# A change to a kernel

A Trainium2 kernel in Tile. Each change is traced through the code before it is run; then its result is given, and at the end why.

## The inputs

The reference program's inputs, by name, type and shape:

~~~text
L0_attn_x: float32 [4, 1024, 256]
L0_attn_Wq_down: float32 [256, 1024]
L0_attn_Wk_down: float32 [256, 1024]
L0_attn_Wv_down: float32 [256, 1024]
L0_attn_Wq_up_c: float32 [64, 8]
L0_attn_Wq_up_e: float32 [64, 8]
L0_attn_Wk_up_c: float32 [64, 8]
L0_attn_Wk_up_e: float32 [64, 8]
L0_attn_Wv_up: float32 [64, 16]
L0_attn_Wc: float32 [256, 256]
L0_ffn_router_w: float32 [8, 256]
L0_ffn_router_b: float32 [8]
L0_ffn_temperature: float32 [1]
L0_ffn_wg: float32 [8, 256, 512]
L0_ffn_wp: float32 [8, 256, 512]
L0_ffn_wo: float32 [8, 512, 256]
~~~

## The kernel

This version passes the check below. Parts that the changes do not touch are left out, as marked.

~~~python
import math
from contextlib import ExitStack
import concourse.bass as bass
import concourse.tile as tile
from concourse import mybir
from concourse.masks import make_identity
from concourse._compat import with_exitstack
F32 = mybir.dt.float32
F32R = mybir.dt.float32r
BF16 = mybir.dt.bfloat16
I32 = mybir.dt.int32
AF = mybir.ActivationFunctionType
ALU = mybir.AluOpType
AX = mybir.AxisListType
N_MX, N_ST, N_BG = (3,2,2)
R_BUFS, X1_BUFS, PT_BUFS, SIDE, SCAT = (1,2,3,0.035,0.07)
EO = 6
SIDE3 = 0.2
BUD3 = ((8,0,8,0),(4,4,8,8))
YB = 2
XG = 2
SCAT3 = 0.4
DZ = 3
HB = 6
SURE = 3
NMX = 1
NDV = 2
HOLE = (0,8)
PR = (200,0,0)
LEAD = 44
PSUM = bass.MemoryType.PSUM
DRAM = bass.MemoryType.DRAM
P = 128
EPS_LN = 1e-5
EPS_GATE = 1e-8
MASKED = -1e30
SINKHORN_ITERS = 3
# ... lines 38 to 54 left out
):
    nc = tc.nc
    B, T, C = x_in.shape
    DH = ups_in.shape[2] // 2
    DHE = DH // 2
    H = C // DH
    E, _, FF = wg_in.shape
    NB = T // P
    CC = C // P
    HG = 4
    NG = H // HG
    QC = 512
    NQC = T // QC
    BPQ = QC // P
    VW = DH + 1
    SLOT = 32
    NROW = 6 * DH
    NFC = FF // P
    scale = 1.0 / math.sqrt(DH)
    BT = B * T
    ER = 512
    SR = 256
    REGION = BT + SR
    NOVER = (2 * BT - 4 * ER + 2 * (SR - 1)) // SR
    NLIST = (E - 1) * REGION + 2 * ER + NOVER * SR
    NLIST += -NLIST % P
    const = ctx.enter_context(tc.tile_pool(name="const", bufs=1))
    sinkp = ctx.enter_context(tc.tile_pool(name="sinkp", bufs=2))
    small = ctx.enter_context(tc.tile_pool(name="small", bufs=4))
    ps_mx = ctx.enter_context(tc.tile_pool(name="ps_mx", bufs=N_MX, space=PSUM))
    ps_st = ctx.enter_context(tc.tile_pool(name="ps_st", bufs=N_ST, space=PSUM))
    ps_bg = ctx.enter_context(tc.tile_pool(name="ps_bg", bufs=N_BG, space=PSUM))
    ps_ac = ctx.enter_context(tc.tile_pool(name="ps_ac", bufs=1, space=PSUM))
    dram = ctx.enter_context(tc.tile_pool(name="dram", bufs=1, space=DRAM))
    work = ctx.enter_context(tc.tile_pool(name="work", bufs=1))
    actx = ctx.enter_context(ExitStack())
    attn = actx.enter_context(tc.tile_pool(name="attn", bufs=1, side="right"))
    exps = actx.enter_context(tc.tile_pool(name="exps", bufs=PT_BUFS, side="right"))
    pctx = ctx.enter_context(ExitStack())
    proj = pctx.enter_context(tc.tile_pool(name="proj", bufs=1))
    def mx_tile(name):
        return ps_mx.tile([P, QC], F32, tag="mx", name=name)
    def bg_tile(name):
        return ps_bg.tile([P, QC], F32, tag="bg", name=name)
    def st_tile(name):
        return ps_st.tile([P, QC], F32, tag="st", name=name)
    turn = [0]
    def any_tile(name):
        turn[0] += 1
        return (mx_tile, bg_tile, mx_tile, st_tile, bg_tile, mx_tile, st_tile)[turn[0] % 7](name)
    nc.scalar.preload_act_table_set("natural_log_exp_and_others")
    NST = 3
    qs = [attn.tile([P, NQC, HG, QC], BF16, name=f"qs{i}") for i in range(NST)]
    ks = [attn.tile([P, NQC, HG, QC], BF16, name=f"ks{i}") for i in range(NST)]
    va = [attn.tile([P, NB, H * VW + SLOT - VW], F32, name=f"va{i}") for i in range(2)]
# ... lines 110 to 112 left out
    ups = small.tile([P, 3, 2 * DH], F32, tag="up", name="ups", bufs=1)
# ... lines 114 to 116 left out
    def load_x(b, half):
        t = proj.tile([P, CC, QC], F32, tag="x_half", name=f"xh{b}_{half}")
        nc.sync.dma_start(
            out=t, in_=x_t[b, :, half * QC : (half + 1) * QC].rearrange("(c p) t -> p c t", p=P)
        )
        x_half[b, half] = t
    load_x(0, 0)
    nc.sync.dma_start(out=down[1], in_=downs[1])
    rope = proj.tile([P, 4, T], F32, name="rope")
    for half in range(NQC):
        cols = slice(half * QC, (half + 1) * QC)
        nc.sync.dma_start(out=rope[:, :, cols], in_=rope_in[:, :, cols].rearrange("k p t -> p k t"))
        if half == 0:
            nc.sync.dma_start(out=down[2], in_=downs[2])
    ident = const.tile([P, P], F32, name="ident")
    make_identity(nc, ident)
    mask = const.tile([P, QC], F32, name="mask")
    nc.gpsimd.memset(mask, 0.0)
    nc.gpsimd.affine_select(
        out=mask[:, QC - P :], in_=mask[:, QC - P :], pattern=[[-1, P]], compare_op=ALU.is_ge,
        fill=MASKED, base=0, channel_multiplier=1,
    )
    reach = const.tile([P, P], F32, name="reach")
    nc.gpsimd.memset(reach, -MASKED)
    nc.gpsimd.affine_select(
        out=reach, in_=reach, pattern=[[1, P]], compare_op=ALU.is_ge, fill=0.0, base=0, channel_multiplier=-1,
    )
    neg_half = const.tile([P, BPQ], F32, name="neg_half")
    nc.gpsimd.memset(neg_half, -0.5)
    for i in range(NST):
        nc.gpsimd.memset(ks[i][NROW : NROW + 2], 1.0)
    for t in va:
        nc.gpsimd.memset(t, 1.0)
    wqk_h = proj.tile([P, CC, 4 * P], F32R, name="wqk_h")
    wqk_l = proj.tile([P, CC, 4 * P], F32R, name="wqk_l")
    wv_h = proj.tile([P, CC, C], F32R, name="wv_h")
    wv_l = proj.tile([P, CC, C], F32R, name="wv_l")
    wc_sb = const.tile([P, CC, C], F32, name="wc_sb")
    rwT = const.tile([P, CC, E], F32, name="rwT")
    rb_sb = const.tile([P, E], F32, name="rb_sb")
    rtemp = const.tile([P, 1], F32, name="rtemp")
    def split(hi, lo, src, sub=None):
        nc.scalar.copy(hi, src)
        (sub or nc.vector).tensor_tensor(lo, src, hi.bitcast(F32), ALU.subtract)
    def mm3(ps, terms):
        n = len(terms)
        for i, (sh, sl, mh, ml) in enumerate(terms):
            nc.tensor.matmul(ps, lhsT=sh, rhs=mh, start=(i == 0), stop=False)
            nc.tensor.matmul(ps, lhsT=sh, rhs=ml, start=False, stop=False)
            nc.tensor.matmul(ps, lhsT=sl, rhs=mh, start=False, stop=(i == n - 1))
    for n in range(3):
# ... lines 168 to 174 left out
        wT = proj.tile([P, QC], F32, tag="r", name=f"wT{n}", bufs=R_BUFS)
# ... lines 176 to 193 left out
    WAIT = -1.0
    attended = {}
    parts = {}
    def project(b, half, tile_):
        if half == 0:
            parts[b] = dram.tile([2, NQC, 3, DH, H, QC], BF16, name=f"parts{b}", tag="parts", bufs=2)
# ... lines 200 to 202 left out
        cols = slice(half * QC, (half + 1) * QC)
        lean = nc.gpsimd if b else nc.vector
        hi = proj.tile([P, CC, QC], F32R, tag="xT_h", name=f"xT_h{n}")
        lo = proj.tile([P, CC, QC], F32R, tag="xT_l", name=f"xT_l{n}")
# ... lines 207 to 209 left out
        if half + 1 < NQC or b + 1 < B:
            load_x(b + (half + 1) // NQC, (half + 1) % NQC)
        def chunk(k):
            ps = tile_(f"qk_ps{n}_{k}")
            cut = slice(k * P, (k + 1) * P)
            mm3(ps, [(wqk_h[:, c, cut], wqk_l[:, c, cut], hi[:, c], lo[:, c]) for c in range(CC)])
            return ps
        def store(k, src, sub, rows):
            lv = proj.tile([P, 3, QC], BF16, tag=f"lv{k}", name=f"lv{n}_{k}")
            nc.scalar.copy(lv[:, 0], src)
            r = proj.tile([P, QC], F32, tag="r", name=f"r{n}_{k}", bufs=R_BUFS)
            sub.tensor_tensor(r, src, lv[:, 0], ALU.subtract)
            nc.scalar.copy(lv[:, 1], r)
            lean.tensor_tensor(lv[:, 2], r, lv[:, 1], ALU.subtract)
            at = 0
            for qk, row, m in rows:
                (nc.gpsimd if b else nc.sync).dma_start(
                    out=pd[qk, half, :, row : row + m].rearrange("k d h t -> (d h) k t"),
                    in_=lv[at : at + m * H],
                )
                at += m * H
        for qk in range(2):
            store(2 + qk, chunk(2 + qk), nc.vector, [(qk, 0, DHE)])
            yield 1.3
        pair = []
        for o in range(2):
            pair.append(chunk(o))
            yield 1.3
        for o in range(2):
            t1 = proj.tile([P, QC], F32, tag="t1", name=f"t1_{n}_{o}", bufs=R_BUFS)
            nc.vector.tensor_tensor(t1, pair[o], rope[:, 2 * o, cols], ALU.mult)
            t2 = proj.tile([P, QC], F32, tag="t2", name=f"t2_{n}_{o}", bufs=R_BUFS)
            nc.vector.tensor_tensor(t2, pair[1 - o], rope[:, 2 * o + 1, cols], ALU.mult)
            lean.tensor_tensor(t1, t1, t2, ALU.add)
            store(o, t1, lean, [(qk, DHE + o * DHE // 2, DHE // 2) for qk in range(2)])
            yield 0.2
        while b >= 2 and not attended.get(b - 2):
            yield WAIT
        dst = va[b % 2][:, half * BPQ : (half + 1) * BPQ, : H * VW]
        for i in range(0, BPQ, 2):
            ps = tile_(f"v_ps{n}_{i}")
            for j in range(2):
                tok = slice((i + j) * P, (i + j + 1) * P)
                mm3(
                    ps[:, j * C : (j + 1) * C],
                    [(hi[:, c, tok], lo[:, c, tok], wv_h[:, c], wv_l[:, c]) for c in range(CC)],
                )
            for j in range(2):
                nc.scalar.copy(
                    dst[:, i + j].rearrange("p (h d) -> p h d", d=VW)[:, :, :DH],
                    ps[:, j * C : (j + 1) * C].rearrange("p (h d) -> p h d", d=DH),
                )
            yield 1.3
    units = [(b, (g,), tuple(range(NQC))) for b in range(B - 1) for g in range(NG)]
    units += [(B - 1, (g, g + 1), (0,)) for g in range(0, NG, 2)]
    units += [(B - 1, (g,), (qc,)) for qc in range(1, NQC) for g in range(NG)]
    def stack(unit, g):
        b, gs, qcs = unit
        i = units.index(unit) % NST
        def of(tiles, h, half):
            return tiles[i][:, gs.index(g) if qcs == (0,) else half, h]
        return (lambda h, half: of(qs, h, half)), (lambda h, half: of(ks, h, half))
    queued = [None]
    def load_stack(unit, halves=None):
        b, gs, qcs = unit
        i = units.index(unit) % NST
        for gi, g in enumerate(gs):
            heads = slice(g * HG, (g + 1) * HG)
            for c, qk_parts in enumerate(((0, 0), (0, 1), (0, 2), (1, 0), (1, 1), (2, 0))):
                for qk, tiles in enumerate((qs, ks)):
                    wanted = halves or (range(qcs[-1] + 1) if qk else qcs)
                    f0, f1 = wanted[0], wanted[-1] + 1
                    s0 = gi if qcs == (0,) else f0
                    rows = tiles[i][:NROW].rearrange("(d c) f h t -> d c f (h t)", c=6)
                    queued[0] = nc.sync.dma_start(
                        out=rows[:, c, s0 : s0 + f1 - f0],
                        in_=parts[b][qk, f0:f1, qk_parts[qk], :, heads].rearrange("f d h t -> d f (h t)"),
                    )
    def row_max(unit):
        b, gs, qcs = unit
        for g, half in [(g, qc) for g in gs for qc in qcs]:
            q, k = stack(unit, g)
            n = f"{b}_{g}_{half}"
            mx = work.tile([P, NQC, HG * BPQ], F32, tag="mx", name=f"mx{n}", bufs=2)
            for h in range(HG):
                for t in range(BPQ):
                    t0 = half * QC + t * P
                    for k0 in range(0, t0 + P, QC):
                        w = min(t0 + P - k0, QC)
                        ps = mx_tile(f"s{n}_{h}_{t}_{k0}")
                        nc.tensor.matmul(
                            ps[:, :w], lhsT=q(h, half)[:NROW, t * P : (t + 1) * P], rhs=k(h, k0 // QC)[:NROW, :w],
                            start=True, stop=True,
                        )
                        m = mx[:, k0 // QC, h * BPQ + t : h * BPQ + t + 1]
                        if k0 < half * QC:
                            nc.vector.tensor_reduce(m, ps, AX.X, ALU.max)
                        else:
                            dump = work.tile([P, QC], BF16, tag="dump", name=f"d{n}_{h}_{t}", bufs=2)
                            nc.vector.tensor_tensor_reduce(
                                out=dump[:, :w], in0=ps[:, :w], in1=mask[:, QC - w :],
                                scale=1.0, scalar=MASKED, op0=ALU.add, op1=ALU.max, accum_out=m,
                            )
                        yield
            for j in range(1, half + 1):
                nc.vector.tensor_tensor(mx[:, 0], mx[:, 0], mx[:, j], ALU.max)
            R = HG * BPQ
            tp = mx_tile(f"mxT{n}")
            nc.tensor.transpose(tp[:R, :P], mx[:, 0], ident)
            nm = work.tile([R, 2, P], BF16, tag="nm", name=f"nm{n}", bufs=2)
            nc.scalar.activation(nm[:, 0], tp[:R, :P], AF.Copy, scale=-1.0)
            nc.vector.scalar_tensor_tensor(nm[:, 1], tp[:R, :P], -1.0, nm[:, 0], ALU.mult, ALU.subtract)
            i = units.index(unit) % NST
            at = gs.index(g) if qcs == (0,) else half
            for j in range(2):
                nc.scalar.dma_start(
                    out=qs[i][NROW + j : NROW + j + 1, at].rearrange("o h t -> o (h t)"), in_=nm[:, j]
                )
            yield 0
# ... lines 329 to 332 left out
    def in_turn(ins):
        if diagonal[0] is not None:
            tc.add_manual_dep(
                ins.ins, diagonal[0].ins.name,
                mybir.DependencyInfo(mybir.DependencyClass.NoSync, mybir.DependencyReason.SCHED_ONLY),
                reason="the attention goes first",
            )
    def attend(unit):
        b, gs, qcs = unit
        for g in gs:
            if qcs == (0,):
                y = late_pool[0].tile([P, QC], F32, name=f"yT{b}_{g}_0")
            else:
                y = work.tile([P, T], F32, tag=f"yT{g}", name=f"yT{b}_{g}", bufs=2 if g == 0 else 1)
# ... lines 347 to 350 left out
        def values(g, qc, kb, lo, pT):
            nkb = (qc + 1) * BPQ
            if kb == 0:
                acc[g, qc] = ps_ac.tile([P, QC], F32, tag="ac", name=f"y{b}_{g}_{qc}")
            for h in (HG - 1, *range(HG - 1)):
                at = (g * HG + h) * VW
                nc.tensor.matmul(
                    acc[g, qc][SLOT * h : SLOT * (h + 1), lo:], lhsT=va[b % 2][:, kb, at : at + SLOT],
                    rhs=pT[:, h, lo:], start=(kb == 0), stop=(kb == nkb - 1),
                )
            if kb == nkb - 1:
                nc.scalar.copy(yT[b, g, qc], acc[g, qc])
        for g, qc in [(g, qc) for g in gs for qc in qcs]:
            q, k = stack(unit, g)
            for kb in range((qc + 1) * BPQ):
                lo = max(0, kb * P - qc * QC)
                n = f"{b}_{g}_{qc}_{kb}"
                pT = exps.tile([P, HG, QC], F32, tag="pT", name=f"pT{n}")
                late = unit in units[len(units) - NMX :]
                w = QC - lo
                m = QC // w if w < 3 * P else 1
                for h in range(HG):
                    if h % m == 0:
                        st = (mx_tile if late and h // m % 2 else st_tile)(f"sT{n}_{h}")
                    nc.tensor.matmul(
                        st[:, h % m * w : (h % m + 1) * w],
                        lhsT=k(h, kb // BPQ)[: NROW + 2, kb % BPQ * P : (kb % BPQ + 1) * P],
                        rhs=q(h, qc)[: NROW + 2, lo:], start=True, stop=True,
                    )
                    if h % m == m - 1:
                        nc.scalar.activation(
                            pT[:, h + 1 - m : h + 1, lo:], st[:, : m * w].rearrange("p (h t) -> p h t", t=w),
                            AF.Exp, scale=scale,
                        )
                    yield
                if kb >= qc * BPQ:
                    block = pT[:, :, lo : lo + P]
                    if unit in units[len(units) - NDV :]:
                        nc.vector.tensor_tensor(
                            block, block, reach.unsqueeze(1).to_broadcast([P, HG, P]), ALU.min
                        )
                    else:
                        diagonal[0] = nc.gpsimd.affine_select(
                            out=block, in_=block, pattern=[[0, HG], [1, P]], compare_op=ALU.is_ge,
# ... lines 395 to 403 left out
    pairs = dram.tile([NLIST, 4], I32, name="pairs")
    results = dram.tile([BT + ER, C], F32, name="results")
    x1_rows = dram.tile([BT, C], F32, name="x1_rows")
    rank = const.tile([P, E], F32, name="rank")
    base = const.tile([P, E], F32, name="base")
    floor = const.tile([P, E], F32, name="floor")
# ... lines 410 to 413 left out
    ones = const.tile([P, P], F32, name="ones")
    nc.gpsimd.memset(ones, 1.0)
    ones_b = const.tile([P, P], BF16, name="ones_b")
    nc.gpsimd.memset(ones_b, 1.0)
    before = const.tile([P, P], BF16, name="before")
# ... lines 419 to 423 left out
    slot_i = const.tile([1, NOVER], I32, name="slot_i")
    nc.gpsimd.iota(slot_i, pattern=[[1, NOVER]], base=0, channel_multiplier=0)
    slot_no = const.tile([1, NOVER], F32, name="slot_no")
    nc.gpsimd.tensor_copy(slot_no, slot_i)
    def prepare():
# ... lines 429 to 431 left out
        PER = NLIST // P
        no_pair = exps.tile([P, HG * QC], F32, tag="pT", name="no_pair")
        no_pair = no_pair[:, : 4 * PER].bitcast(I32).rearrange("p (n w) -> p n w", w=4)
        nc.gpsimd.iota(no_pair[:, :, 3], pattern=[[1, PER]], base=0, channel_multiplier=PER)
        nc.vector.tensor_single_scalar(no_pair[:, :, 0], no_pair[:, :, 3], ER - 1, ALU.bitwise_and)
        nc.vector.tensor_single_scalar(no_pair[:, :, 1], no_pair[:, :, 0], BT, ALU.bitwise_or)
        nc.vector.memset(no_pair[:, :, 2:4], 0)
        nc.gpsimd.dma_start(out=pairs.rearrange("(p n) w -> p n w", p=P), in_=no_pair)
        nc.gpsimd.dma_start(
            out=results[BT:].rearrange("(n p) c -> p n c", p=P),
            in_=mask[:, :C].unsqueeze(1).to_broadcast([P, ER // P, C]),
        )
        nc.sync.dma_start(out=rwT, in_=router_w.rearrange("(c p) e -> p c e", p=P))
        nc.sync.dma_start(out=rb_sb, in_=router_b.partition_broadcast(P))
        nc.sync.dma_start(out=rtemp, in_=temperature.partition_broadcast(P))
        nc.vector.tensor_scalar_max(rtemp, rtemp, 0.1)
# ... lines 448 to 450 left out
    def layernorm(x, n):
        mv = small.tile([P, BPQ, 2], F32, tag="mv", name=f"mv_{n}", bufs=2)
        for i in range(BPQ):
            st = small.tile([P, 6], F32, tag="bnst", name=f"bnst_{n}_{i}")
            nc.vector.bn_stats(st, x[:, i, :])
            nc.vector.bn_aggr(mv[:, i, :], st)
        rstd = small.tile([P, BPQ], F32, tag="rstd", name=f"rstd_{n}", bufs=2)
        nc.gpsimd.tensor_scalar_add(rstd, mv[:, :, 1], EPS_LN)
# ... lines 459 to 463 left out
    no_deps = {}
    def apart(what, kind, ins, others):
        seen = no_deps.setdefault(what, {})
        for o in others:
            for i in seen.get(o, ()):
                tc.declare_no_dep(ins.ins, i, reason="they touch rows of their own")
        seen.setdefault(kind, []).append(ins.ins)
    logits = {}
    def early_pool():
        return tc.tile_pool(name="early", bufs=1, reuse_waits="tile")
    def ffn_pool():
        return tc.tile_pool(name="ffn", bufs=1, side="right", reuse_waits="tile")
    def finish(b, halves=range(NQC), alone=False):
        if b not in logits:
            logits[b] = sinkp.tile([P, NB, E], F32, tag="lg", name=f"lg{b}")
        lg = logits[b]
        for half in halves:
            n = f"{b}_{half}"
            x1 = work.tile([P, BPQ, C], F32, tag="x1", name=f"x1_{n}", bufs=X1_BUFS)
            with tc.issue_after(queued[0].ins):
                nc.sync.dma_start(
                    out=x1, in_=x_in[b, half * QC : (half + 1) * QC].rearrange("(n p) c -> p n c", p=P)
                )
            yns, zTs, pos, xTs, rts = {}, {}, {}, {}, {}
            def own_tile(name):
                turn[0] += 1
                if alone and turn[0] % 3 == 0:
                    return ps_ac.tile([P, QC], F32, tag="ac", name=name)
                return bg_tile(name)
            def f_normal(i):
                tp = (any_tile if alone else bg_tile)(f"yt_ps{n}_{i}")
                for g in range(NG):
                    nc.tensor.transpose(
                        tp[:, g * P : (g + 1) * P], yT[b, g, half][:, i * P : (i + 1) * P], ident
                    )
                yv = tp.rearrange("p (h s) -> p h s", s=SLOT)
                rec = small.tile([P, H], F32, tag="rec", name=f"rec{n}_{i}")
                nc.vector.reciprocal(rec, yv[:, :, DH])
                yn = yns[i] = work.tile([P, H, DH], F32, tag="yn", name=f"yn{n}_{i}", bufs=YB)
                nc.vector.tensor_tensor(
                    yn, yv[:, :, :DH], rec.unsqueeze(2).to_broadcast([P, H, DH]), ALU.mult
                )
            def f_turn(i, src, of, name):
                if i % 2 == 0:
                    of[i // 2] = own_tile(f"{name}_ps{n}_{i}")
                tp = of[i // 2][:, i % 2 * C : (i % 2 + 1) * C]
                for c in range(CC):
                    nc.tensor.transpose(tp[:, c * P : (c + 1) * P], src[:, c * P : (c + 1) * P], ident)
                pool, bufs = (early, BPQ) if alone else (work, YB)
                zT = zTs[i] = pool.tile([P, CC, P], F32, tag="zT", name=f"{name}{n}_{i}", bufs=bufs)
                nc.scalar.copy(zT, tp.rearrange("p (c n) -> p c n", c=CC))
            def f_out(i):
                if i % 2 == 0:
                    pos[i // 2] = own_tile(f"po{n}_{i}")
                po = pos[i // 2][:, i % 2 * C : (i % 2 + 1) * C]
                for c in range(CC):
                    nc.tensor.matmul(
                        po, lhsT=zTs[i][:, c, :], rhs=wc_sb[:, c, :], start=(c == 0), stop=(c == CC - 1)
                    )
                nc.vector.tensor_tensor(x1[:, i, :], x1[:, i, :], po, ALU.add)
            def f_score(i):
                if not rts:
                    rts[0] = own_tile(f"rt{n}")
                for c in range(CC):
                    nc.tensor.matmul(
                        rts[0][:, i * E : (i + 1) * E], lhsT=zTs[i][:, c, :], rhs=rwT[:, c, :],
                        start=(c == 0), stop=(c == CC - 1),
                    )
            wide = BPQ if alone else 2
            for i0 in range(0, BPQ, wide):
                for i in range(i0, i0 + wide):
# ... lines 535 to 543 left out
            r0 = b * T + half * QC
            store = nc.sync if alone else nc.gpsimd
            ins = store.dma_start(
                out=x1_rows[r0 : r0 + QC].rearrange("(n p) c -> p n c", p=P), in_=x1
            )
            own = store.dma_start(
                out=results[r0 : r0 + QC].rearrange("(n p) c -> p n c", p=P), in_=x1
            )
            if b == B - 1:
                apart("x1", "last", ins, ("early",))
                apart("results", "last", own, ("early",))
            yield 0.1
            for i0 in range(0, BPQ, wide):
# ... lines 557 to 559 left out
                for i in range(i0, i0 + wide):
                    f_score(i)
                    yield 0.3
            dst = lg[:, half * BPQ : (half + 1) * BPQ, :]
            nc.vector.tensor_tensor(
                dst, rts[0][:, : BPQ * E].rearrange("p (n e) -> p n e", e=E),
                rb_sb.unsqueeze(1).to_broadcast([P, BPQ, E]), ALU.add,
            )
            nc.vector.tensor_scalar(dst, dst, rtemp, None, ALU.mult)
            yield 0.1
    def per_block(ap):
        return ap.unsqueeze(2).to_broadcast([P, NB, E])
    def per_expert(ap):
        return ap.unsqueeze(1).to_broadcast([P, NB, E])
    def route(b):
        lg = logits[b]
        def tiny(name):
            return sinkp.tile([P, NB], F32, tag=name, name=f"{name}{b}")
        def wide(name):
            return sinkp.tile([P, NB, E], F32, tag=name, name=f"{name}{b}")
        for it in range(SINKHORN_ITERS):
            m = tiny("sk_m")
            nc.vector.tensor_reduce(m, lg, AX.X, ALU.max)
            yield 0.0
            nc.vector.tensor_tensor(lg, lg, per_block(m), ALU.subtract)
            yield 0.0
            ex = wide("sk_ex")
# ... lines 587 to 596 left out
            pm = sinkp.tile([P, E], F32, tag="sk_pm", name=f"sk_pm{b}_{it}")
# ... lines 598 to 606 left out
            es = sinkp.tile([P, E], F32, tag="sk_es", name=f"sk_es{b}_{it}")
# ... lines 608 to 610 left out
            nm = sinkp.tile([E, 1], F32, tag="sk_nm", name=f"sk_nm{b}_{it}")
            nc.vector.tensor_reduce(nm, tp[:E, :P], AX.X, ALU.max, negate=True)
            yield 0.0
            wt = sinkp.tile([E, P], F32, tag="sk_wt", name=f"sk_wt{b}_{it}")
            nc.scalar.activation(wt, tp[:E, :P], AF.Exp, bias=nm)
            dm = sinkp.tile([E, E], F32, tag="sk_dm", name=f"sk_dm{b}_{it}")
            nc.vector.tensor_scalar(dm, ident[:E, :E], nm, None, ALU.mult)
            yield 0.0
            ws = sinkp.tile([E, P], F32, tag="sk_ws", name=f"sk_ws{b}_{it}")
            ct = sinkp.tile([E, 1], F32, tag="sk_ct", name=f"sk_ct{b}_{it}")
# ... lines 621 to 625 left out
            cl = sinkp.tile([E, 1], F32, tag="sk_cl", name=f"sk_cl{b}_{it}")
            nc.scalar.activation(cl, ct, AF.Ln)
            yield 0.0
            dg = sinkp.tile([E, E], F32, tag="sk_dg", name=f"sk_dg{b}_{it}")
# ... lines 630 to 676 left out
        ent = sinkp.tile([P, NB, 2, 4], I32, tag="ent", name=f"ent{b}")
# ... lines 678 to 687 left out
        both = sinkp.tile([P, NB, E], BF16, tag="so_m", name=f"so_m{b}")
        nc.vector.tensor_tensor(both, picks[0], picks[1], ALU.add)
        yield 0.0
        sums = sinkp.tile([P, E], F32, tag="so_s", name=f"so_s{b}")
        nc.vector.tensor_reduce(sums, both.rearrange("p n e -> p e n"), AX.X, ALU.add)
        mf = both.rearrange("p n e -> p (n e)")
        NE = NB * E
        ps = bg_tile(f"so_ps{b}")
# ... lines 696 to 710 left out
        at = sinkp.tile([P, 2, NB], F32, tag="so_a", name=f"so_a{b}")
# ... lines 712 to 717 left out
        ati = sinkp.tile([P, 2, NB], I32, tag="so_i", name=f"so_i{b}")
# ... lines 719 to 732 left out
    def tab(name, shape):
        return small.tile([1, *shape], F32, tag=name, name=name, bufs=1)
# ... lines 735 to 738 left out
    def lay_out():
# ... lines 740 to 742 left out
        needi = small.tile([1, E], I32, tag="needi", name="needi", bufs=1)
# ... lines 744 to 772 left out
        tables["slots"] = small.tile([1, 2, NOVER], I32, tag="ti", name="ti", bufs=1)
        nc.vector.tensor_copy(tables["slots"], table)
        tables["filled"] = small.tile([1, 1], I32, name="filled", bufs=1)
        nc.vector.tensor_copy(tables["filled"], upto[:, E - 1 :])
        yield 0.0
    def value(r, s, top):
        return nc.values_load(
            tables["slots"][0:1, r, s : s + 1], engines=[mybir.EngineType.SP], min_val=0, max_val=top,
            skip_runtime_bounds_check_because="worked out on the chip from counts that add up to 2 * B * T",
        )
    added = []
    def after(ins, other):
        tc.add_manual_dep(
            ins.ins, other.ins.name,
            mybir.DependencyInfo(mybir.DependencyClass.Sync, mybir.DependencyReason.DATA),
            reason="rows that both may touch",
        )
    class Slot:
        def __init__(self, which, s):
            self.which, self.s, self.name = which, s, f"{which}_{s}"
            self.rows = SR if which == 2 else ER
            self.blocks = self.rows // P
            self.raw, self.hl = [None] * 3, [None] * 3
            self.like = None
    lists = {}
    def pairs_of(k):
        if k.which == 2:
            row = value(1, k.s, NLIST - SR)
            k.ent = const.tile([P, k.blocks, 4], I32, name=f"ent_{k.name}")
# ... lines 802 to 805 left out
        if k.which not in lists:
            ent = lists[k.which] = const.tile([P, E, k.blocks, 4], I32, name=f"ents{k.which}")
# ... lines 808 to 815 left out
    def gather(k):
        k.xg = early.tile([P, ER // P, C], F32, tag="xg", name=f"xg{k.name}", bufs=XG)
        for j in range(k.blocks):
            ins = nc.gpsimd.indirect_dma_start(
                out=k.xg[:, j], out_offset=None, in_=x1_rows[: BT if k.which else BT - T],
                in_offset=bass.IndirectOffsetOnAxis(ap=k.ent[:, j, 0:1], axis=0),
            )
            if not k.which:
                in_turn(ins)
                apart("x1", "early", ins, ("last",))
    def weights(k, i):
        if k.like is not None:
            return
        if k.which == 2:
            if i == 0:
                k.e = value(0, k.s, E - 1)
            rows_e = bass.ds(k.e, 1)
        else:
            rows_e = slice(k.s, k.s + 1)
        w, n, f = ((wg_in, CC, FF), (wp_in, CC, FF), (wo_in, NFC, C))[i]
        t = k.raw[i] = early.tile([P, n, f], F32, tag=f"w{i}", name=f"w{i}_{k.name}")
        nc.sync.dma_start(out=t, in_=w[rows_e].rearrange("e (k p) f -> p (e k) f", p=P))
    def halves(k, i):
        if k.like is not None:
            k.hl[i] = k.like.hl[i]
            return
        w = k.raw[i]
        hi = ffn.tile(list(w.shape), F32R, tag=f"wh{i}", name=f"wh{i}_{k.name}", bufs=2)
        lo = ffn.tile(list(w.shape), F32R, tag=f"wl{i}", name=f"wl{i}_{k.name}", bufs=2)
        for n in range(w.shape[1] * w.shape[2] // QC):
            split(*(t.rearrange("p k f -> p (k f)")[:, n * QC : (n + 1) * QC] for t in (hi, lo, w)))
        k.hl[i] = hi, lo
    def rows(k, tile_):
        k.xh = early.tile([P, CC, ER], F32R, tag="xh", name=f"xh{k.name}", bufs=2)
        k.xl = early.tile([P, CC, ER], F32R, tag="xl", name=f"xl{k.name}", bufs=2)
        for c in range(CC):
            tp = tile_(f"xgT_ps{k.name}_{c}")
            for j in range(k.blocks):
                nc.tensor.transpose(tp[:, j * P : (j + 1) * P], k.xg[:, j, c * P : (c + 1) * P], ident)
            split(k.xh[:, c, : k.rows], k.xl[:, c, : k.rows], tp[:, : k.rows])
    def slot(k, between):
        R = k.rows
        hs = []
        for f in range(NFC):
            cut = slice(f * P, (f + 1) * P)
            if 2 * R > QC:
                gate, lin = (mx_tile(f"{i}p{k.name}_{f}") for i in "gl")
            else:
                both = mx_tile(f"gp{k.name}_{f}")
                gate, lin = both[:, :R], both[:, R:]
            for (h_, l_), ps in zip(k.hl, (gate, lin)):
                mm3(ps, [(h_[:, c, cut], l_[:, c, cut], k.xh[:, c, :R], k.xl[:, c, :R]) for c in range(CC)])
            r = early.tile([P, ER], F32, tag="relu", name=f"relu{k.name}_{f}", bufs=3)[:, :R]
            nc.scalar.activation(r, gate, AF.Relu)
            nc.vector.tensor_tensor(r, r, lin, ALU.mult)
            hh, hlo = (
                ffn.tile([P, ER], F32R, tag=i, name=f"{i}{k.name}_{f}", bufs=HB)[:, :R] for i in ("hh", "hl")
            )
            split(hh, hlo, r)
            hs.append((hh, hlo))
            next(between, None)
        mine = []
        h_, l_ = k.hl[2]
        for j in range(k.blocks):
            cut = slice(j * P, (j + 1) * P)
            if j % 2 == 0:
                both = st_tile(f"eo{k.name}_{j}")
            po = both[:, j % 2 * C : (j % 2 + 1) * C]
            mm3(po, [(hs[f][0][:, cut], hs[f][1][:, cut], h_[:, f], l_[:, f]) for f in range(NFC)])
            eo = early.tile([P, C], F32, tag="eo", name=f"eo{k.name}_{j}", bufs=EO)
# ... lines 886 to 898 left out
        for _ in between:
            pass
    def drain(gen):
        for _ in gen:
            pass
    class Lane:
        def __init__(self):
            self.todo, self.spent, self.budget = [], 0.0, 0.0
        def add(self, name, gen):
            self.todo.append((name, gen))
        def one(self):
            while self.todo:
                try:
                    c = next(self.todo[0][1])
                    return 0.0 if c is None else c
                except StopIteration:
                    self.todo.pop(0)
            return None
        def give(self, budget):
            self.budget += budget
            while self.todo and self.spent < self.budget:
                c = self.one()
                if c is None or c == WAIT:
                    self.spent = self.budget
                    break
                self.spent += max(c, 0.05)
            if not self.todo:
                self.spent = self.budget
        def until(self, name):
            while any(n == name for n, _ in self.todo):
                if self.one() is None:
                    break
    drain(project(0, 0, any_tile))
    load_stack(units[0], (0,))
    drain(project(0, 1, any_tile))
    load_stack(units[0], (1,))
    load_stack(units[1])
    maxima = (1 if step is None else step for u in units for step in row_max(u))
    early = project(1, 0, bg_tile)
    attended_to = maxed = 0
    for n in range(HG * BPQ + 1):
        maxed += next(maxima)
        if n % 3 == 2:
            next(early, None)
    lane, side = Lane(), Lane()
    lane.add("P1", early)
    lane.add("P1", project(1, 1, bg_tile))
    lane.add("prepare", prepare())
    budget = {0: (8.0, 8.0, 8.0, 11.3), 1: (9.5, 9.5, 6.0, 11.3), 2: (9.5, 9.5, 6.0, 0.0)}
    first = [Slot(0, e) for e in range(E)]
    second = [Slot(1, e) for e in reversed(range(E))]
    second[0].like = first[-1]
    further = [Slot(2, n) for n in range(NOVER)]
    early = None
    def begin_early():
        pairs_of(first[0])
        for i in range(3):
            weights(first[0], i)
        gather(first[0])
    routed = [0]
    for i, unit in enumerate(units):
# ... lines 960 to 962 left out
        if g == 0 and qcs[0] == 0 and b > 0:
# ... lines 964 to 970 left out
            if last:
                lane.until(f"P{b}")
                pctx.close()
                late_pool[0] = pctx.enter_context(tc.tile_pool(name="late", bufs=1, reuse_waits="tile"))
# ... lines 975 to 981 left out
        give = BUD3[qcs[0]][g] if last else budget[b][g]
        for n, over in enumerate(attend(unit)):
# ... lines 984 to 997 left out
            with tc.high_priority(offset=PR[1]):
                lane.give(give / steps)
            if routed[0] < b and not any(m == f"F{b - 1}" for m, _ in lane.todo):
                routed[0] = b
                side.add("R", route(b - 1))
            at = n - HG * BPQ * (len(qcs) - 1)
            hole[0] = qcs[-1] > 0 and HOLE[0] <= at < HOLE[1]
            with tc.high_priority(offset=PR[2]):
                side.give(SIDE3 if last else SIDE)
            if last and routed[0] == b and not side.todo and early is None:
                early = pctx.enter_context(early_pool())
                begin_early()
        if gs[-1] == NG - 1:
            attended[b] = True
    hole[0] = True
    side.until("R")
    lane.until("F")
    if early is None:
        early = pctx.enter_context(early_pool())
        begin_early()
    rows(first[0], bg_tile)
    actx.close()
    experts = ctx.enter_context(ExitStack())
    ffn = experts.enter_context(ffn_pool())
    for gen in (finish(B - 1, (1,), alone=True), route(B - 1), lay_out()):
        drain(gen)
    filled = nc.values_load(
# ... lines 1025 to 1027 left out
    def begin(keys, n, given):
        if n == len(keys):
            return
        k, nxt = keys[n], keys[n + 1] if n + 1 < len(keys) else None
        early_next = nxt is not None and (nxt.which == 0 or k.which > 0)
        if n not in given and (k.which and (n == 0 or not keys[n - 1].which)):
            pairs_of(k)
            gather(k)
# ... lines 1036 to 1048 left out
    def run(keys, given=()):
        drain(begin(keys, 0, given))
        for n, key in enumerate(keys):
            slot(key, begin(keys, n + 1, given))
# ... lines 1053 to 1059 left out
    zp = ctx.enter_context(tc.tile_pool(name="zp", bufs=1))
    y_rows = out.rearrange("b t c -> (b t) c")
    zs = {}
    def rows_of(of, i, cut=slice(0, BPQ)):
        return of[i * QC : (i + 1) * QC].rearrange("(p n) c -> p n c", p=P)[:, cut]
    def load_z(i):
        z = zp.tile([P, CC, FF], F32, tag="z", name=f"z{i}", bufs=BT // QC)
        z = zs[i] = z.rearrange("p k f -> p (k f)").rearrange("p (n c) -> p n c", c=C)
        nc.sync.dma_start(out=z, in_=rows_of(results, i))
    def store_z(i, z, cut=slice(0, BPQ)):
        nc.sync.dma_start(out=rows_of(y_rows, i, cut), in_=z[:, cut])
# ... lines 1071 to 1074 left out
    for i in range(n_z):
        z = zs.pop(i)
        mv = small.tile([P, BPQ, 2], F32, tag="mv", name=f"mv_f{i}", bufs=2)
        for j in range(BPQ):
            st = small.tile([P, 6], F32, tag="bnst", name=f"bnst_f{i}_{j}")
            nc.vector.bn_stats(st, z[:, j, :])
            nc.vector.bn_aggr(mv[:, j, :], st)
        rstd = small.tile([P, BPQ], F32, tag="rstdz", name=f"rstd_f{i}", bufs=4)
        nc.gpsimd.tensor_scalar_add(rstd, mv[:, :, 1], EPS_LN / 4)
        nc.gpsimd.tensor_tensor(rstd, rstd, neg_half, ALU.pow)
        off = small.tile([P, BPQ], F32, tag="offz", name=f"off_f{i}", bufs=4)
# ... lines 1086 to 1102 left out
_OUTS = [((4, 1024, 256), 'float32')]
def _rope_tables(t, dim, heads):
    import numpy as np
    inv_freq = np.float32(1.0) / np.float32(10000.0) ** (np.arange(0, dim, 2, dtype=np.float32) / np.float32(dim))
    freqs = np.arange(t, dtype=np.float32)[:, None] * inv_freq.astype(np.float32)[None, :]
    emb = np.concatenate((freqs, freqs), axis=-1)
    cos, sin = np.cos(emb).astype(np.float32).T, np.sin(emb).astype(np.float32).T
    tables = (cos[0::2], -sin[0::2], cos[1::2], sin[1::2])
    return np.stack([np.tile(np.repeat(a, heads, axis=0), (2, 1)) for a in tables])
# ... lines 1112 to 1114 left out
    _, t, c = a['x'].shape
# ... lines 1116 to 1118 left out
    def parts(s):
        e = a[f'W{s}_up_e']
        return np.concatenate([a[f'W{s}_up_c'], e[:, 0::2], e[:, 1::2]], axis=1)
# ... lines 1122 to 1141 left out
def kernel(**inputs):
# ... lines 1143 to 1149 left out
    for name, a in _laid_out(inputs).items():
        arrays[f"in_{name}_dram"] = a
        args.append(nc.dram_tensor(f"in_{name}_dram", a.shape, _mybir.dt.from_np(a.dtype), kind="ExternalInput").ap())
    for i, (shape, dtype) in enumerate(_OUTS):
        dt = _mybir.dt.from_np(_np.dtype(dtype))
        args.append(nc.dram_tensor(f"out_{i}_dram", shape, dt, kind="ExternalOutput").ap())
# ... lines 1156 to 1161 left out
~~~

## The check

Each version is built for the chip and then run in the instruction-level simulator with its race detector on. The run must end, and the outputs must be finite and agree with the reference within bounds. A version can fail by a data race, a semaphore race, a deadlock, NaN or inf, wrong values, a read of memory that it has not written, or a refusal by the build. The simulator fills memory that was never written with NaN and refuses most reads of bytes that still belong to an earlier tile. Tile gives a tile its slot at its first write; tiles of one tag take their slots in the order in which the code first writes them, while other ready work may be reordered; a deadlock over slots is found when the kernel is built.

## Change 1, to the kernel above

~~~diff
--- before.py
+++ after.py
@@ -12,7 +12,7 @@
 AF = mybir.ActivationFunctionType
 ALU = mybir.AluOpType
 AX = mybir.AxisListType
-N_MX, N_ST, N_BG = (3,2,2)
+N_MX, N_ST, N_BG = (2,2,1)
 R_BUFS, X1_BUFS, PT_BUFS, SIDE, SCAT = (1,2,3,0.035,0.07)
 EO = 6
 SIDE3 = 0.2
@@ -93,15 +93,21 @@
     pctx = ctx.enter_context(ExitStack())
     proj = pctx.enter_context(tc.tile_pool(name="proj", bufs=1))
     def mx_tile(name):
-        return ps_mx.tile([P, QC], F32, tag="mx", name=name)
+        return ps_mx.tile([P, 2 * QC], F32, tag="mx", name=name)
     def bg_tile(name):
         return ps_bg.tile([P, QC], F32, tag="bg", name=name)
     def st_tile(name):
         return ps_st.tile([P, QC], F32, tag="st", name=name)
-    turn = [0]
+    turn, spare = [0], []
     def any_tile(name):
         turn[0] += 1
-        return (mx_tile, bg_tile, mx_tile, st_tile, bg_tile, mx_tile, st_tile)[turn[0] % 7](name)
+        if not (turn[0] % 7) % 2:
+            if not spare:
+                both = mx_tile(name)
+                spare.append(both[:, QC:])
+                return both[:, :QC]
+            return spare.pop()
+        return (bg_tile, st_tile, st_tile)[turn[0] % 7 // 2](name)
     nc.scalar.preload_act_table_set("natural_log_exp_and_others")
     NST = 3
     qs = [attn.tile([P, NQC, HG, QC], BF16, name=f"qs{i}") for i in range(NST)]
@@ -130,10 +136,10 @@
             nc.sync.dma_start(out=down[2], in_=downs[2])
     ident = const.tile([P, P], F32, name="ident")
     make_identity(nc, ident)
-    mask = const.tile([P, QC], F32, name="mask")
+    mask = const.tile([P, T], BF16, name="mask")
     nc.gpsimd.memset(mask, 0.0)
     nc.gpsimd.affine_select(
-        out=mask[:, QC - P :], in_=mask[:, QC - P :], pattern=[[-1, P]], compare_op=ALU.is_ge,
+        out=mask[:, T - P :], in_=mask[:, T - P :], pattern=[[-1, P]], compare_op=ALU.is_ge,
         fill=MASKED, base=0, channel_multiplier=1,
     )
     reach = const.tile([P, P], F32, name="reach")
@@ -231,17 +237,17 @@
         for qk in range(2):
             store(2 + qk, chunk(2 + qk), nc.vector, [(qk, 0, DHE)])
             yield 1.3
-        pair = []
+        own, others = [], []
         for o in range(2):
-            pair.append(chunk(o))
+            ps = chunk(o)
+            for of, tag, row in ((own, "own", 2 * o), (others, "oth", 3 - 2 * o)):
+                t = proj.tile([P, QC], F32, tag=f"{tag}{o}", name=f"{tag}{n}_{o}", bufs=R_BUFS)
+                nc.vector.tensor_tensor(t, ps, rope[:, row, cols], ALU.mult)
+                of.append(t)
             yield 1.3
         for o in range(2):
-            t1 = proj.tile([P, QC], F32, tag="t1", name=f"t1_{n}_{o}", bufs=R_BUFS)
-            nc.vector.tensor_tensor(t1, pair[o], rope[:, 2 * o, cols], ALU.mult)
-            t2 = proj.tile([P, QC], F32, tag="t2", name=f"t2_{n}_{o}", bufs=R_BUFS)
-            nc.vector.tensor_tensor(t2, pair[1 - o], rope[:, 2 * o + 1, cols], ALU.mult)
-            lean.tensor_tensor(t1, t1, t2, ALU.add)
-            store(o, t1, lean, [(qk, DHE + o * DHE // 2, DHE // 2) for qk in range(2)])
+            lean.tensor_tensor(own[o], own[o], others[1 - o], ALU.add)
+            store(o, own[o], lean, [(qk, DHE + o * DHE // 2, DHE // 2) for qk in range(2)])
             yield 0.2
         while b >= 2 and not attended.get(b - 2):
             yield WAIT
@@ -290,32 +296,30 @@
         for g, half in [(g, qc) for g in gs for qc in qcs]:
             q, k = stack(unit, g)
             n = f"{b}_{g}_{half}"
-            mx = work.tile([P, NQC, HG * BPQ], F32, tag="mx", name=f"mx{n}", bufs=2)
+            mx = work.tile([P, HG * BPQ], F32, tag="mx", name=f"mx{n}", bufs=2)
             for h in range(HG):
                 for t in range(BPQ):
-                    t0 = half * QC + t * P
-                    for k0 in range(0, t0 + P, QC):
-                        w = min(t0 + P - k0, QC)
-                        ps = mx_tile(f"s{n}_{h}_{t}_{k0}")
+                    if half or t % 2 == 0:
+                        both = mx_tile(f"s{n}_{h}_{t}")
+                    at = 0 if half else t % 2 * QC
+                    w = half * QC + (t + 1) * P
+                    for k0 in range(0, w, QC):
+                        m = min(w - k0, QC)
                         nc.tensor.matmul(
-                            ps[:, :w], lhsT=q(h, half)[:NROW, t * P : (t + 1) * P], rhs=k(h, k0 // QC)[:NROW, :w],
-                            start=True, stop=True,
+                            both[:, at + k0 : at + k0 + m], lhsT=q(h, half)[:NROW, t * P : (t + 1) * P],
+                            rhs=k(h, k0 // QC)[:NROW, :m], start=True, stop=True,
                         )
-                        m = mx[:, k0 // QC, h * BPQ + t : h * BPQ + t + 1]
-                        if k0 < half * QC:
-                            nc.vector.tensor_reduce(m, ps, AX.X, ALU.max)
-                        else:
-                            dump = work.tile([P, QC], BF16, tag="dump", name=f"d{n}_{h}_{t}", bufs=2)
+                        if k0 + m == w:
+                            dump = work.tile([P, T], BF16, tag="dump", name=f"d{n}_{h}_{t}", bufs=1)
                             nc.vector.tensor_tensor_reduce(
-                                out=dump[:, :w], in0=ps[:, :w], in1=mask[:, QC - w :],
-                                scale=1.0, scalar=MASKED, op0=ALU.add, op1=ALU.max, accum_out=m,
+                                out=dump[:, :w], in0=both[:, at : at + w], in1=mask[:, T - w :], scale=1.0,
+                                scalar=MASKED, op0=ALU.add, op1=ALU.max,
+                                accum_out=mx[:, h * BPQ + t : h * BPQ + t + 1],
                             )
                         yield
-            for j in range(1, half + 1):
-                nc.vector.tensor_tensor(mx[:, 0], mx[:, 0], mx[:, j], ALU.max)
             R = HG * BPQ
-            tp = mx_tile(f"mxT{n}")
-            nc.tensor.transpose(tp[:R, :P], mx[:, 0], ident)
+            tp = bg_tile(f"mxT{n}")
+            nc.tensor.transpose(tp[:R, :P], mx, ident)
             nm = work.tile([R, 2, P], BF16, tag="nm", name=f"nm{n}", bufs=2)
             nc.scalar.activation(nm[:, 0], tp[:R, :P], AF.Copy, scale=-1.0)
             nc.vector.scalar_tensor_tensor(nm[:, 1], tp[:R, :P], -1.0, nm[:, 0], ALU.mult, ALU.subtract)
@@ -371,7 +375,10 @@
                 m = QC // w if w < 3 * P else 1
                 for h in range(HG):
                     if h % m == 0:
-                        st = (mx_tile if late and h // m % 2 else st_tile)(f"sT{n}_{h}")
+                        if late and h // m % 2:
+                            st = mx_tile(f"sT{n}_{h}")[:, :QC]
+                        else:
+                            st = st_tile(f"sT{n}_{h}")
                     nc.tensor.matmul(
                         st[:, h % m * w : (h % m + 1) * w],
                         lhsT=k(h, kb // BPQ)[: NROW + 2, kb % BPQ * P : (kb % BPQ + 1) * P],
@@ -437,9 +444,11 @@
         nc.vector.tensor_single_scalar(no_pair[:, :, 1], no_pair[:, :, 0], BT, ALU.bitwise_or)
         nc.vector.memset(no_pair[:, :, 2:4], 0)
         nc.gpsimd.dma_start(out=pairs.rearrange("(p n) w -> p n w", p=P), in_=no_pair)
+        none = exps.tile([P, HG * QC], F32, tag="pT", name="none")[:, :C]
+        nc.vector.memset(none, 0.0)
         nc.gpsimd.dma_start(
             out=results[BT:].rearrange("(n p) c -> p n c", p=P),
-            in_=mask[:, :C].unsqueeze(1).to_broadcast([P, ER // P, C]),
+            in_=none.unsqueeze(1).to_broadcast([P, ER // P, C]),
         )
         nc.sync.dma_start(out=rwT, in_=router_w.rearrange("(c p) e -> p c e", p=P))
         nc.sync.dma_start(out=rb_sb, in_=router_b.partition_broadcast(P))
@@ -487,11 +496,13 @@
             yns, zTs, pos, xTs, rts = {}, {}, {}, {}, {}
             def own_tile(name):
                 turn[0] += 1
-                if alone and turn[0] % 3 == 0:
+                if not alone or turn[0] % 3 == 1:
+                    return bg_tile(name)
+                if turn[0] % 3 == 0:
                     return ps_ac.tile([P, QC], F32, tag="ac", name=name)
-                return bg_tile(name)
+                return mx_tile(name)[:, :QC]
             def f_normal(i):
-                tp = (any_tile if alone else bg_tile)(f"yt_ps{n}_{i}")
+                tp = (st_tile if alone else bg_tile)(f"yt_ps{n}_{i}")
                 for g in range(NG):
                     nc.tensor.transpose(
                         tp[:, g * P : (g + 1) * P], yT[b, g, half][:, i * P : (i + 1) * P], ident
@@ -522,12 +533,19 @@
                     )
                 nc.vector.tensor_tensor(x1[:, i, :], x1[:, i, :], po, ALU.add)
             def f_score(i):
-                if not rts:
-                    rts[0] = own_tile(f"rt{n}")
+                if i % 2 == 0:
+                    rts[i // 2] = own_tile(f"rt{n}_{i}")
+                rt = rts[i // 2]
                 for c in range(CC):
                     nc.tensor.matmul(
-                        rts[0][:, i * E : (i + 1) * E], lhsT=zTs[i][:, c, :], rhs=rwT[:, c, :],
+                        rt[:, i % 2 * E : (i % 2 + 1) * E], lhsT=zTs[i][:, c, :], rhs=rwT[:, c, :],
                         start=(c == 0), stop=(c == CC - 1),
+                    )
+                if i % 2:
+                    at = half * BPQ + i - 1
+                    nc.vector.tensor_tensor(
+                        lg[:, at : at + 2], rt[:, : 2 * E].rearrange("p (n e) -> p n e", e=E),
+                        rb_sb.unsqueeze(1).to_broadcast([P, 2, E]), ALU.add,
                     )
             wide = BPQ if alone else 2
             for i0 in range(0, BPQ, wide):
@@ -561,10 +579,6 @@
                     f_score(i)
                     yield 0.3
             dst = lg[:, half * BPQ : (half + 1) * BPQ, :]
-            nc.vector.tensor_tensor(
-                dst, rts[0][:, : BPQ * E].rearrange("p (n e) -> p n e", e=E),
-                rb_sb.unsqueeze(1).to_broadcast([P, BPQ, E]), ALU.add,
-            )
             nc.vector.tensor_scalar(dst, dst, rtemp, None, ALU.mult)
             yield 0.1
     def per_block(ap):
@@ -858,11 +872,8 @@
         hs = []
         for f in range(NFC):
             cut = slice(f * P, (f + 1) * P)
-            if 2 * R > QC:
-                gate, lin = (mx_tile(f"{i}p{k.name}_{f}") for i in "gl")
-            else:
-                both = mx_tile(f"gp{k.name}_{f}")
-                gate, lin = both[:, :R], both[:, R:]
+            both = mx_tile(f"gp{k.name}_{f}")
+            gate, lin = both[:, :R], both[:, R : 2 * R]
             for (h_, l_), ps in zip(k.hl, (gate, lin)):
                 mm3(ps, [(h_[:, c, cut], l_[:, c, cut], k.xh[:, c, :R], k.xl[:, c, :R]) for c in range(CC)])
             r = early.tile([P, ER], F32, tag="relu", name=f"relu{k.name}_{f}", bufs=3)[:, :R]
@@ -934,6 +945,7 @@
     load_stack(units[0], (1,))
     load_stack(units[1])
     maxima = (1 if step is None else step for u in units for step in row_max(u))
+    spare.clear()
     early = project(1, 0, bg_tile)
     attended_to = maxed = 0
     for n in range(HG * BPQ + 1):
@@ -1015,7 +1027,7 @@
     if early is None:
         early = pctx.enter_context(early_pool())
         begin_early()
-    rows(first[0], bg_tile)
+    rows(first[0], st_tile)
     actx.close()
     experts = ctx.enter_context(ExitStack())
     ffn = experts.enter_context(ffn_pool())
~~~

### Trace

1. The hunks, in order.
   - PSUM buffer counts go from (3,2,2) to (2,2,1), and `mx_tile` doubles to `[P, 2 * QC]`.
   - `any_tile` hands out halves of an mx tile through `spare`.
   - `mask` becomes `[P, T]` BF16.
   - `project` replaces `pair`, `t1`, `t2` by tags own0, own1, oth0, oth1.
   - `row_max` reduces up to 1024 columns at once, with `mx` `[P, 16]` and one `dump`; its transpose goes to bg.
   - `attend` takes half of an mx tile in the late unit.
   - `prepare` zeroes `results` from `none`, tag pT.
   - `own_tile` and `f_normal` choose other pools; `f_score` works per pair and adds the bias itself.
   - `slot` takes one mx tile for gate and lin.
   - `spare.clear()` is added; `rows(first[0])` uses st.

2. PSUM space. A mx tile is 1024 x 4 = 4096 bytes, two banks. The sum is 2x2 + 2 + 1 + 1 (ac) = 8 banks, exactly the eight of 2 KiB that the Trainium skill's PSUM page gives. It fits.

3. `any_tile`. `turn % 7` of 0, 2, 4, 6 takes the mx branch; 1, 3, 5 index 0, 1, 2, so bg, st, st. First trips: turn 1 bg, turn 2 opens mx and returns columns 0:512, turn 3 st, turn 4 pops columns 512:1024, turn 5 st, turn 6 opens another. Can a half-used tile block its own second half? Only one spare is outstanding, and the next mx tile is opened after the spare is popped, with two slots. After `project(0, 1)`, `spare.clear()` drops any half; an unused half has no accessor and so delays no release. The halves lie in separate banks, so a `start=True` in one leaves the other's written bits alone.

4. `mask`. The memset covers all 1024 columns and the select the last 128. -1e30 is within BF16 range. The reduce reads `mask[:, T - w :]`: w=128 gives only the triangle, w=640 gives 512 zeros then the triangle, w=1024 everything. The former F32 source for `results[BT:]` is replaced by `none`, memset by VectorE over C columns before the DMA reads exactly those, so the DMA casts nothing. `none` has the byte size of the other pT tiles, and its only later reader is that DMA, so its slot comes back.

5. Rotary terms. o=0 writes own0 = ps0*rope[0] and oth0 = ps0*rope[3]; o=1 writes own1 = ps1*rope[2] and oth1 = ps1*rope[1]. Then own0 + others[1] = ps0*rope[0] + ps1*rope[1], and own1 + others[0] = ps1*rope[2] + ps0*rope[3]. Both equal the old sums. Each ps is consumed before the next chunk opens, which a single bg slot needs: the old `pair` held two. GpSimd as `lean` touches only SBUF here.

6. `row_max`, half=0: t=0 opens `both`, at=0, w=128; t=1 has at=512, w=256; t=2 opens a new tile; t=3 has at=512, w=512. Half=1, t=0: matmuls write 0:512 and 512:640, and the reduce reads 0:640; at t=3 it reads 0:1024. Every column read was written in that tile. Each matmul stays in one bank. The read over two banks has a single PSUM input, the other being SBUF; the advanced-details page of the Trainium skill says that trn2 reads multiple PSUM banks in one instruction. `accum_out` fills columns 0 to 15 of `mx`, so the transpose of `[P, 16]` reads nothing unwritten. Yields stay 16 and 32 plus one, so the interleaving counts do not move.

7. One bg slot. Does a bg tile's remaining use ever depend on a later bg tile? `project` opens and consumes each chunk without a yield, and its v tiles likewise. The mxT tile is written and read without a yield. In `finish` the printed danger was `rts[0]`, open over all four blocks while `f_turn` of the second pair opened another bg tile. With wide=2 the pair's scores now finish in their own tile: i=0 opens, i=1 writes and the bias add reads, before the next pair's turn. Columns `i % 2 * E` match the read `: 2 * E`, and `at` is half*4 + 0 or 2, so `lg` is covered before the multiply by `rtemp`.

8. Tiles left open across yields: another generator may open a bg tile between two writes, for instance mxT between `f_out(0)` and `f_out(1)`. `f_out(1)` needs `zTs[1]`, `x1` and `wc_sb`, none of which depends on mxT. Other ready work may be reordered, so the older tile can finish and release. The order of `f_normal`, `f_turn` and `f_out` inside the block loop, and some of the tiles in `route`, are left out, so their use of one slot cannot be settled here.

9. Alone path. `f_normal` uses st, and `own_tile` cycles mx, ac and bg: remainder 1 is bg, 0 is ac, 2 is half an mx tile. Each tile closes from data made earlier. `acc` accumulators of ac were copied out by `values` before that. No circular claim appears.

10. `slot`. R=512 puts gate in bank 0 and lin in bank 1 of one tile. R=256 puts both in bank 0 at 0:256 and 256:512; lin's first matmul starts after gate's group is complete and clears bits, not data, so gate stays. In `attend` the late `[:, :QC]` stays in one bank, and m*w never exceeds 512.

11. SBUF. `mask` stays 2048 bytes; `dump` is 1 x 2048 instead of 2 x 1024; `mx` shrinks. `proj` grows from two to four tags of 2 KiB at R_BUFS=1, so 4 KiB. The total cannot be formed, since several tiles are in left-out lines; this stays an open risk.

12. Weighing. No printed line yields a race, a stale read or a wrong value. The riskiest new access is the single bg slot shared by four generators, closed in the printed part by the per-pair `rts` and by consuming each `ps` at once into own and oth. What remains is a slot cycle in unseen lines, then the 4 KiB of space. The forecast is a pass.

Verdict before the run: it passes the check (chance of passing: 75 in 100).

### Result

The version passed the check.

## Why change 1 passed

A near version deadlocked:

~~~text
DeadlockException: Deadlock detected!
Tile ynT_ps3_1_0_8549 (needed by I-8550, InstMatmult from kernel.py::522) is waiting for a slot of tag 'bg' of pool 'ps_bg' (bufs=1); all of that tag's slots are held by yt_ps3_1_3_8540.
Tile yn3_1_2_8538 (needed by I-8539, InstTensorTensor from kernel.py::514) is waiting for a slot of tag 'yn' of pool 'work' (bufs=2); all of that tag's slots are held by yn3_1_0_8521, yn3_1_1_8530.
Tile xg0_4_9346 (needed by I-9349, InstDMACopy from kernel.py::833) is waiting for a slot of tag 'xg' of pool 'early' (bufs=2); all of that tag's slots are held by xg0_2_8940, xg0_3_9143.
[cut]
~~~

From that version to this one:

~~~diff
--- before.py
+++ after.py
@@ -503,5 +503,5 @@
                 return mx_tile(name)[:, :QC]
             def f_normal(i):
-                tp = (any_tile if alone else bg_tile)(f"yt_ps{n}_{i}")
+                tp = (st_tile if alone else bg_tile)(f"yt_ps{n}_{i}")
                 for g in range(NG):
                     nc.tensor.transpose(
~~~

The rule comes from the message and the stated slot rule: a tile keeps its slot until its last use, and a one-slot tag must not hold a tile whose last use waits on a later tile of that tag.

The tightest place is `finish(..., alone=True)`, where `wide = BPQ`, four blocks, but `yn` has `bufs=YB`, two. The loop body is left out; the names suggest that the `f_normal` calls precede the `f_turn` calls (likely).

In the near version `any_tile` put `yt_ps3_1_3` into `bg`, which has one slot. That tile is released after `yn3_1_3` is written from it. `yn3_1_2` comes earlier in the tag and waits for a slot held by `yn3_1_0` and `yn3_1_1`. Freeing `yn3_1_0` needs the transposes into `ynT_ps3_1_0`, and that tile waits for `bg`. The cycle is closed. The `xg0_4` line is likely a consequence, not a part of it.

In the version that passes, `(st_tile if alone else bg_tile)` gives blocks 2 and 3 the two `st` slots. `own_tile` draws from `mx`, `ac` and `bg`, so `f_turn(0)` can proceed and free `yn`. Before the change, `bg` had two slots, and `any_tile` returned `bg` at positions three apart, so blocks 2 and 3 held at most one.

On a chip. No chip run of this version is shown, and a pass in the simulator leaves that open.

The trace in hindsight. The forecast was right, but the deciding reason is only half there. Step 9 noted that `f_normal` uses st and `own_tile` uses mx, ac and bg, which is what breaks the cycle.

Its words "Each tile closes from data made earlier" are false: the st tiles of blocks 2 and 3 close only when `yn` slots come free, `yn` has two for four blocks, and they are freed by the later `ynT` tiles.

Step 12 therefore named the per-pair `rts` and the `project` terms as the closing lines and passed over this one. Step 8 left the unseen loop order and `route` open, and step 11 the SBUF total; the build and run settle both for this version.

To carry over. When a PSUM tag is cut to one slot, follow each of its tiles to the tile its last reader writes, and check whether that output's own slot is freed only through a later tile of the cut tag.
